# A change to a kernel

A Trainium2 kernel in Tile for eight cores. Each change is traced through the code before it is run; then its result is given, and at the end why.

## The inputs

From the reference program:

~~~python
kernel_name = 'mk_flamingo_gated_d1_seqx_r4_434a43'
~~~

The reference program's inputs, by name, type and shape, before any split over the cores:

~~~text
x: bfloat16 [2, 1024, 256]
ctx_1024: bfloat16 [2, 64, 256]
mask_1x1xSxS2_fk1: bfloat16 [1, 1, 1024, 64]
g_xattn: bfloat16 [1]
g_ffn: bfloat16 [1]
L0_xattn_Wq: bfloat16 [256, 256]
L0_xattn_bq: bfloat16 [256]
L0_xattn_Wk: bfloat16 [256, 256]
L0_xattn_bk: bfloat16 [256]
L0_xattn_Wv: bfloat16 [256, 256]
L0_xattn_bv: bfloat16 [256]
L0_xattn_Wo: bfloat16 [256, 256]
L0_xattn_bo: bfloat16 [256]
L0_ffn_W_fc: bfloat16 [1024, 256]
L0_ffn_b_fc: bfloat16 [1024]
L0_ffn_A_fc: bfloat16 [16, 256]
L0_ffn_B_fc: bfloat16 [1024, 16]
L0_ffn_W_proj: bfloat16 [256, 1024]
L0_ffn_b_proj: bfloat16 [256]
L0_ffn_A_proj: bfloat16 [16, 1024]
L0_ffn_B_proj: bfloat16 [256, 16]
~~~

## The kernel

This version passes the check below.

~~~python
import numpy as np
import ml_dtypes
import concourse.bass as bass
import concourse.tile as tile
from concourse import mybir
from concourse.libnrt import get_dma_mask_from_physical
from concourse.replica_groups import logical_to_physical_core_id, CoreAddress
BF = mybir.dt.bfloat16
F16 = mybir.dt.float16
F32 = mybir.dt.float32
ACTF = mybir.ActivationFunctionType
ALU = mybir.AluOpType
AX = mybir.AxisListType
ET = mybir.EngineType
MAGIC = 1536.0
NEG4 = -4.0e9
SEQ = ("core_b", "hbm")
def input_shard_spec():
    return {
        "x": ("core_a", SEQ, None),
        "ctx_1024": ("core_a", None, None),
        "mask_1x1xSxS2_fk1": (None, None, SEQ, None),
    }
def _consts():
    p = np.arange(128)
    ident = np.eye(128, dtype=np.float32)
    gmask = p[:, None] // 16 == np.arange(8)[None, :]
    hmask = (p[:, None] % 64) // 16 == np.arange(4)[None, :]
    return np.concatenate([ident, gmask, hmask], 1).astype(ml_dtypes.bfloat16)
def kernel(tc: tile.TileContext, ins: dict, outs: list) -> None:
    nc = tc.nc
    ins = {k: v[tuple(slice(None) for _ in v.shape)] for k, v in ins.items()}
    out = outs[0][:, :, :].flatten_outer_dims()
    cnp = _consts()
    cdram = nc.inline_tensor(cnp, name="kconst")
    with (
        tc.sbuf_pool(name="sb", bufs=1) as sb,
        tc.psum_pool(name="psa", bufs=6) as psa,
        tc.psum_pool(name="psb", bufs=2) as psb,
    ):
        _n = [0]
        def S(shape, dt, name):
            return sb.tile(shape, dt, name=name)
        def bank(pool, tag, shape, dt):
            _n[0] += 1
            full = pool.tile([128, 512 if dt == F32 else 1024], dt, name=f"{tag}{_n[0]}", tag=tag)
            n = int(np.prod(shape[1:]))
            ap = full[0 : shape[0], 0:n]
            if len(shape) == 3:
                ap = ap.rearrange("p (a b) -> p a b", a=shape[1])
            return ap
        def PA(shape=(128, 512), dt=F32):
            return bank(psa, "pa", shape, dt)
        def PP(shape=(128, 512), dt=F32):
            return bank(psb, "pp", shape, dt)
        def mm(out_, lhsT, rhs, start=False, stop=False):
            nc.tensor.matmul(out_, lhsT, rhs, start=start, stop=stop)
        const = S([128, cnp.shape[1]], BF, "const")
        x_sb = S([128, 2, 256], BF, "x_sb")
        ctx = S([128, 256], BF, "ctx")
        mask = S([128, 2, 64], BF, "mask")
        wq = S([128, 2, 256], BF, "wq")
        wk = S([128, 2, 256], BF, "wk")
        wv = S([128, 2, 256], BF, "wv")
        wo = S([128, 2, 256], BF, "wo")
        wf = S([128, 8, 256], BF, "wf")
        wp = S([128, 2, 1024], BF, "wp")
        wsh = S([128, 2, 256], BF, "wsh")
        every = S([2, 8], BF, "every")
        bq = S([128, 128], BF, "bq")
        bk = S([128, 128], BF, "bk")
        bv = S([128, 256], BF, "bv")
        bo = S([128, 256], BF, "bo")
        bf = S([128, 128], BF, "bf")
        bp = S([128, 256], BF, "bp")
        af = S([128, 256], BF, "af")
        bfc = S([128, 8, 16], BF, "bfc")
        ap_ = S([128, 1024], BF, "ap")
        bpj = S([128, 2, 16], BF, "bpj")
        gates = S([128, 2], BF, "gates")
        ones = S([128, 128], BF, "ones")
        warm = S([128, 512], BF, "warm")
        eps = S([128, 1], F32, "eps")
        vb = S([128, 8, 34], BF, "vb")
        bpm = S([128, 2, 128], BF, "bpm")
        qm = S([128, 4, 256], BF, "qm")
        km = S([128, 4, 4, 64], BF, "km")
        ctxT = S([128, 2, 2, 64], BF, "ctxT")
        id16 = S([128, 128], F16, "id16")
        tg = S([128, 2], F32, "tg")
        ident = const[:, 0:128]
        gmask = const[:, 128:136]
        hmask = const[:, 136:140]
        w2 = lambda n: ins[n].rearrange("(h p) o -> p h o", p=128)
        row = lambda n: ins[n].rearrange("(a o) -> a o", a=1)
        hp = lambda n: ins[n].rearrange("(h p) -> h p", p=128)
        nc.scalar.preload_act_table_set("natural_log_exp_and_others")
        nc.vector.memset(warm[:], 0.0)
        nc.vector.memset(bk[:], 0.0)
        nc.vector.memset(bq[:], 0.0)
        nc.vector.memset(ctx[64:128, :], 0.0)
        nc.vector.memset(bv[:], 0.0)
        nc.vector.memset(eps[:], 1e-5)
        nc.vector.memset(ones[:], 1.0)
        nc.vector.memset(vb[:], 0.0)
        nc.vector.memset(vb[0:64, :, 32:33], 1.0)
        nc.vector.memset(vb[64:128, :, 33:34], 1.0)
        nc.vector.memset(bo[:], 0.0)
        nc.vector.memset(ap_[:], 0.0)
        nc.vector.memset(bpm[:], 0.0)
        nc.vector.memset(bf[:], 0.0)
        nc.vector.memset(bp[:], 0.0)
        nc.sync.dma_start(x_sb[:], ins["x"][0].rearrange("(t p) d -> p t d", p=128))
        nc.scalar.dma_start(const[:], cdram[:, :])
        nc.sync.dma_start(ctx[0:64, :], ins["ctx_1024"][0])
        pid = nc.sync.partition_id()
        nc.scalar.dma_start(wk[:], w2("L0_xattn_Wk"))
        nc.scalar.dma_start(wq[:], w2("L0_xattn_Wq"))
        m0 = ins["mask_1x1xSxS2_fk1"][0, 0].rearrange("(t p) k -> p t k", p=128)
        nc.scalar.dma_start(mask[:], m0)
        nc.sync.dma_start(wsh[:, 0, :], ins["L0_ffn_W_fc"][bass.ds(pid * 128, 128), :])
        nc.sync.dma_start(
            wsh[:, 1, :], ins["L0_ffn_W_proj"][bass.ds(pid * 32, 32), :].rearrange("r (a c) -> r a c", a=4)
        )
        nc.sync.dma_start(wv[:], w2("L0_xattn_Wv"))
        nc.sync.dma_start(wf[:], ins["L0_ffn_W_fc"].rearrange("(b p) i -> p b i", p=128))
        nc.sync.dma_start(bo[0:1, :], row("L0_xattn_bo"))
        nc.sync.dma_start(wo[:], w2("L0_xattn_Wo"))
        nc.sync.dma_start(wp[:], ins["L0_ffn_W_proj"].rearrange("(b p) f -> p b f", p=128))
        nc.sync.dma_start(ap_[0:32, :], ins["L0_ffn_A_proj"].unsqueeze(0).to_broadcast([2, 16, 1024]))
        nc.sync.dma_start(bp[0:1, :], row("L0_ffn_b_proj"))
        nc.sync.dma_start(bf[0:8, :], ins["L0_ffn_b_fc"].rearrange("(b p) -> b p", p=128))
        res = {}
        fsc = {}
        def layernorm(src, t, tag):
            st = S([128, 6], F32, f"st{tag}{t}")
            mv = S([128, 2], F32, f"mv{tag}{t}")
            rs = S([128, 1], F32, f"rs{tag}{t}")
            xn = S([128, 256], BF, f"xn{tag}{t}")
            nc.vector.bn_stats(st[:], src)
            yield
            nc.vector.bn_aggr(mv[:], st[:])
            nc.scalar.activation(rs[:], mv[:, 1:2], ACTF.Ln, bias=eps[:])
            yield
            res["ln", t] = nc.scalar.activation(rs[:], rs[:], ACTF.Exp, scale=-0.5)
            yield
            nc.vector.tensor_scalar(xn[:], src, mv[:, 0:1], rs[:], op0=ALU.subtract, op1=ALU.mult)
            pt = PA((128, 2, 128), BF)
            for h in range(2):
                nc.tensor.transpose(pt[:, h, :], xn[:, h * 128 : (h + 1) * 128], ident)
            yield
            xT = S([128, 2, 128], BF, f"xT{tag}{t}")
            if tag == "a":
                nc.scalar.copy(xT[:], pt)
            else:
                nc.vector.tensor_scalar(xT[:], pt, fsc["f"][0], None, op0=ALU.mult)
            res[tag, t] = xT
            yield
        def keys():
            pc = PA((128, 2, 128), BF)
            for h in range(2):
                nc.tensor.transpose(pc[:, h, :], ctx[:, h * 128 : (h + 1) * 128], ident)
            yield
            nc.vector.tensor_copy(ctxT[:], pc[:, :, 0:64].unsqueeze(2).to_broadcast([128, 2, 2, 64]))
            yield
            pk3 = PA((128, 2, 64))
            mm(pk3, bk[:], ident[:, 0:2].unsqueeze(2).to_broadcast([128, 2, 64]), start=True)
            for h in range(2):
                for c in range(2):
                    mm(pk3[:, h], wk[:, c, h * 128 : (h + 1) * 128], ctxT[:, c, 0, :], stop=(h == 1 and c == 1))
            yield
            for q in range(2):
                b = 64 * q
                nc.vector.tensor_tensor(
                    km[b : b + 64, q::2],
                    pk3[b : b + 64].unsqueeze(2).to_broadcast([64, 2, 4, 64]),
                    hmask[b : b + 64].unsqueeze(1).unsqueeze(3).to_broadcast([64, 2, 4, 64]),
                    op=ALU.mult,
                )
                yield
        def neg_block(base, gs):
            nc.vector.tensor_scalar(
                km[base : base + 64, gs::2],
                ident[base : base + 64, base : base + 64].unsqueeze(1).unsqueeze(1).to_broadcast([64, 2, 4, 64]),
                NEG4, None, op0=ALU.mult,
            )
        def maskrows():
            pm = PA((128, 2, 128), BF)
            for t in range(2):
                for b in (0, 64):
                    nc.tensor.transpose(pm[b : b + 64, t, :], mask[:, t], ident)
            yield
            for t in range(2):
                for base, gs in ((64, 0), (0, 1)):
                    nc.scalar.copy(
                        qm[base : base + 64, gs::2, t * 128 : (t + 1) * 128],
                        pm[base : base + 64, t].unsqueeze(1).to_broadcast([64, 2, 128]),
                    )
                yield
        def values():
            pv = PA((128, 256))
            mm(pv, ones[:], bv[:], start=True)
            for c in range(2):
                mm(pv, ctxT[:, c].rearrange("p a k -> p (a k)"), wv[:, c, :], stop=(c == 1))
            yield
            for q in range(2):
                b = 64 * q
                nc.scalar.copy(
                    vb[b : b + 64, :, 16 * q : 16 * q + 16],
                    pv[b : b + 64].rearrange("p (j q d) -> p j q d", q=2, d=16)[:, :, q, :],
                )
            yield
        def tanh_gates():
            nc.scalar.activation(tg[:], gates[:], ACTF.Exp, scale=2.0)
            yield
            nc.vector.tensor_scalar(tg[:], tg[:], 1.0, None, op0=ALU.add)
            yield
            nc.vector.reciprocal(tg[:], tg[:])
            yield
            nc.vector.tensor_scalar(tg[:], tg[:], -2.0, 1.0, op0=ALU.mult, op1=ALU.add)
            yield
        def attention(t):
            tok = slice(t * 128, (t + 1) * 128)
            yield from layernorm(x_sb[:, t, :], t, "a")
            xT = res["a", t]
            pq3 = PA((128, 2, 128))
            mm(pq3, bq[:], ident[:, 0:2].unsqueeze(2).to_broadcast([128, 2, 128]), start=True)
            for h in range(2):
                for c in range(2):
                    mm(pq3[:, h], wq[:, c, h * 128 : (h + 1) * 128], xT[:, c, :], stop=(h == 1 and c == 1))
            yield
            nc.scalar.copy(qm[64:128, 1::2, tok], pq3[64:128])
            nc.vector.tensor_copy(qm[0:64, 0::2, tok], pq3[0:64])
            yield
            nm = S([128, 16], BF, f"nm{t}")
            pT = S([128, 8, 128], BF, f"pT{t}")
            pst = {}
            for c in range(2):
                ps = PA()
                for g2 in range(2):
                    g = 2 * c + g2
                    mm(
                        ps[:, g2 * 256 : (g2 + 1) * 256], qm[:, g, tok], km[:, g].rearrange("p a k -> p (a k)"),
                        start=(g2 == 0), stop=(g2 == 1),
                    )
                nc.vector.tensor_reduce(
                    nm[:, c * 8 : (c + 1) * 8], ps.rearrange("p (h k) -> p h k", k=64),
                    axis=AX.X, op=ALU.max, negate=True,
                )
                pst[c] = PA()
                for j in range(4):
                    mm(
                        pst[c][:, j * 128 : (j + 1) * 128],
                        km[:, 2 * c + j // 2, 2 * (j % 2) : 2 * (j % 2) + 2].rearrange("p a k -> p (a k)"),
                        qm[:, 2 * c + j // 2, tok], start=(j == 0),
                    )
                yield
            po = PA((128, 8, 34))
            for c in range(2):
                for j in range(4):
                    for q in range(2):
                        h0 = c * 8 + 2 * j + q
                        mm(
                            pst[c][64 * q : 64 * q + 64, j * 128 : (j + 1) * 128],
                            nm[:, h0 : h0 + 1].to_broadcast([128, 64]), ident, stop=(j == 3),
                        )
                nc.scalar.activation(
                    pT[:, c * 4 : (c + 1) * 4, :], pst[c].rearrange("p (j q) -> p j q", j=4), ACTF.Exp, scale=0.25
                )
                yield
            for j in range(8):
                mm(po[:, j], pT[:, j, :], vb[:, j, :], start=(j == 0), stop=(j == 7))
            rc = S([128, 8, 2], F32, f"rc{t}")
            nc.vector.reciprocal(rc[:], po[:, :, 32:34])
            yield
            at = S([128, 256], BF, f"at{t}")
            nc.vector.tensor_tensor(
                at[:].rearrange("p (j q d) -> p j q d", q=2, d=16),
                po[:, :, 0:32].rearrange("p j (q d) -> p j q d", q=2),
                rc[:].unsqueeze(3).to_broadcast([128, 8, 2, 16]), op=ALU.mult,
            )
            yield
            pw = PA((128, 256))
            mm(pw, ones[:], bo[:], start=True)
            pt = PA((128, 2, 128), BF)
            for h in range(2):
                nc.tensor.transpose(pt[:, h, :], at[:, h * 128 : (h + 1) * 128], ident)
            aT = S([128, 2, 128], BF, f"aT{t}")
            nc.scalar.copy(aT[:], pt)
            yield
            for h in range(2):
                mm(pw, aT[:, h, :], wo[:, h, :], stop=(h == 1))
            x1t = S([128, 256], F32, f"x1{t}")
            res["x1", t] = x1t
            nc.vector.scalar_tensor_tensor(x1t[:], pw, tg[:, 0:1], x_sb[:, t, :], op0=ALU.mult, op1=ALU.add)
            yield
            yield from layernorm(x1t[:], t, "b")
        def absmax():
            am = S([128, 2], BF, "am")
            nc.vector.tensor_reduce(am[:], wsh[:], axis=AX.X, op=ALU.max, apply_absolute_value=True)
            yield
            p1 = PP((2, 128), BF)
            nc.tensor.transpose(p1, am[:], ident)
            yield
            m1 = S([2, 1], BF, "m1")
            nc.vector.tensor_reduce(m1[:], p1, axis=AX.X, op=ALU.max)
            with tc.collective(replica_groups=[list(range(8))], shared_outs=[every[:]], sems=1) as cc:
                (sem,) = cc.sems
                ev = every[:].unsqueeze(2)
                cc.remote_dma_broadcast_einops(ev, m1[:], remote_sem=sem, repeat="R p f -> S p R f")
                cc.wait_inc(sem, 16, acquire=[every[:]])
            yield
        def scales():
            dg = S([2, 2, 8], BF, "dg")
            nc.vector.tensor_tensor(
                dg[:], every[:].unsqueeze(1).to_broadcast([2, 2, 8]),
                ident[0:2, 0:2].unsqueeze(2).to_broadcast([2, 2, 8]), op=ALU.mult,
            )
            p2 = PP((128, 2, 8))
            mm(p2, ones[0:2, :], dg[:], start=True, stop=True)
            yield
            wmax = S([128, 2], F32, "wmax")
            sc = S([128, 2], F32, "sc")
            inv = S([128, 2], F32, "inv")
            inv2 = S([128, 2], F32, "inv2")
            nc.vector.tensor_reduce(wmax[:], p2, axis=AX.X, op=ALU.max)
            yield
            nc.vector.tensor_scalar(sc[:], wmax[:], 1.0 / 127.0, None, op0=ALU.mult)
            yield
            nc.vector.reciprocal(inv[:], sc[:])
            yield
            nc.vector.tensor_scalar(inv2[:], inv[:], 2.0, None, op0=ALU.mult)
            for k, tag in enumerate("fp"):
                fsc[tag] = tuple(v[:, k : k + 1] for v in (sc, inv, inv2))
            yield
        def evacuate(eng, dst, src):
            if eng:
                nc.scalar.activation(dst, src, ACTF.Copy, bias=-MAGIC)
            else:
                nc.vector.tensor_scalar(dst, src, -MAGIC, None, op0=ALU.add)
        wfT = S([128, 2, 1024], BF, "wfT")
        wpT = S([128, 8, 256], BF, "wpT")
        btm = S([128, 8, 128], BF, "btm")
        pbt = S([128, 128], BF, "pbt")
        pbp = S([32, 128], BF, "pbp")
        gmf = S([32, 2], F32, "gmf")
        afs = S([128, 256], BF, "afs")
        q16 = S([128, 8, 256], F16, "q16")
        p16 = S([128, 2, 1024], F16, "p16")
        tgp = S([128, 1], F32, "tgp")
        bps = S([128, 256], BF, "bps")
        def lora():
            p = PP((128, 128), BF)
            nc.tensor.transpose(p, bfc[:].rearrange("p b r -> p (b r)"), ident)
            yield
            nc.scalar.copy(pbt[:], p)
            nc.gpsimd.tensor_tensor(
                btm[:], pbt[:].unsqueeze(1).to_broadcast([128, 8, 128]),
                gmask.unsqueeze(2).to_broadcast([128, 8, 128]), op=ALU.mult,
            )
            yield
            p = PP((32, 128), BF)
            nc.tensor.transpose(p, bpj[:].rearrange("p b r -> p (b r)"), ident)
            yield
            nc.scalar.copy(pbp[:], p)
            nc.gpsimd.tensor_copy(gmf[:], gmask[0:32, 0:2])
            yield
        def scaled_small():
            psc, pinv, pinv2 = fsc["p"]
            nc.gpsimd.tensor_scalar(afs[:], af[:], fsc["f"][2], 0.0, op0=ALU.mult, op1=ALU.add)
            for u in range(2):
                d = p16[:, :, 512 * u : 512 * u + 512]
                nc.gpsimd.tensor_scalar(d, wp[:, :, 512 * u : 512 * u + 512], pinv, MAGIC, op0=ALU.mult, op1=ALU.add)
            for ob in range(2):
                nc.gpsimd.tensor_scalar(
                    bpm[0:32, ob, :], pbp[:], pinv2[0:32], gmf[:, ob : ob + 1], op0=ALU.mult, op1=ALU.mult
                )
            nc.gpsimd.tensor_scalar(bps[:], bp[:], pinv, 0.0, op0=ALU.mult, op1=ALU.add)
            yield
            nc.vector.tensor_tensor(tgp[:], psc, tg[:, 1:2], op=ALU.mult)
            yield
        def prep_f():
            sc, inv, inv2 = fsc["f"]
            for u in range(2):
                d = q16[:, 4 * u : 4 * u + 4]
                nc.vector.tensor_scalar(d, wf[:, 4 * u : 4 * u + 4], inv, MAGIC, op0=ALU.mult, op1=ALU.add)
                yield
                nc.vector.tensor_scalar(d, d, MAGIC + 127, MAGIC - 128, op0=ALU.min, op1=ALU.max)
                yield
            for u in range(2):
                for ih in range(2):
                    pw = PP()
                    mm(
                        pw, afs[:, ih * 128 : (ih + 1) * 128],
                        btm[:, 4 * u : 4 * u + 4].rearrange("p b q -> p (b q)"), start=True,
                    )
                    for b in range(4):
                        mm(
                            pw[:, b * 128 : (b + 1) * 128], q16[:, 4 * u + b, ih * 128 : (ih + 1) * 128], id16[:],
                            stop=(b == 3),
                        )
                    yield
                    evacuate(u == 0 or ih == 0, wfT[:, ih, u * 512 : (u + 1) * 512], pw)
                    yield
        def prep_p():
            for u in range(2):
                d = p16[:, :, 512 * u : 512 * u + 512]
                nc.vector.tensor_scalar(d, d, MAGIC + 127, MAGIC - 128, op0=ALU.min, op1=ALU.max)
                yield
            for u in range(4):
                pw = PP()
                for b in range(2):
                    fb = 2 * u + b
                    for ob in range(2):
                        mm(
                            pw[:, b * 256 + ob * 128 : b * 256 + (ob + 1) * 128],
                            p16[:, ob, fb * 128 : (fb + 1) * 128], id16[:], start=(b == 0 and ob == 0),
                        )
                for b in range(2):
                    fb = 2 * u + b
                    mm(
                        pw[:, b * 256 : (b + 1) * 256], ap_[:, fb * 128 : (fb + 1) * 128],
                        bpm[:].rearrange("p b q -> p (b q)"), stop=(b == 1),
                    )
                yield
                evacuate(u % 2, wpT[:, 2 * u : 2 * u + 2, :].rearrange("p b o -> p (b o)"), pw)
                yield
        ot = {}
        def ffn(t):
            gT = S([128, 8, 128], BF, f"gT{t}")
            for c in range(2):
                ph = PA()
                mm(
                    ph.rearrange("p (b q) -> p b q", b=4), bf[:],
                    ident[:, 4 * c : 4 * c + 4].unsqueeze(2).to_broadcast([128, 4, 128]), start=True,
                )
                for b in range(4):
                    fb = 4 * c + b
                    for ih in range(2):
                        mm(
                            ph[:, b * 128 : (b + 1) * 128], wfT[:, ih, fb * 128 : (fb + 1) * 128],
                            res["b", t][:, ih, :], stop=(b == 3 and ih == 1),
                        )
                nc.scalar.activation(
                    gT[:, c * 4 : (c + 1) * 4, :], ph.rearrange("p (b q) -> p b q", b=4), ACTF.Gelu
                )
                yield
            py = PA((128, 256))
            mm(py, ones[:], bps[:], start=True)
            for fb in range(8):
                mm(py, gT[:, fb, :], wpT[:, fb, :], stop=(fb == 7))
            o = S([128, 256], BF, f"o{t}")
            nc.vector.scalar_tensor_tensor(o[:], py, tgp[:], res["x1", t][:], op0=ALU.mult, op1=ALU.add)
            ot[t] = o
            yield
        pwarm = PA()
        def heat(n):
            for _ in range(n):
                mm(pwarm, warm[:, 0:128], warm[:], start=True, stop=True)
        class Steps:
            def __init__(self, gen):
                self.gen, self.done = gen, 0
            def __call__(self, upto):
                while self.done < upto:
                    next(self.gen)
                    self.done += 1
        with tc.manual_schedule(engines={ET.PE, ET.Activation, ET.DVE, ET.Pool}):
            for t, n in ((bk, "k"), (bq, "q")):
                nc.gpsimd.dma_start(t[0:2, :], hp(f"L0_xattn_b{n}"))
            nc.gpsimd.dma_start(bfc[:], ins["L0_ffn_B_fc"].rearrange("(b p) r -> p b r", p=128))
            nc.gpsimd.dma_start(bv[0:1, :], row("L0_xattn_bv"))
            nc.gpsimd.dma_start(bpj[:], ins["L0_ffn_B_proj"].rearrange("(b p) r -> p b r", p=128))
            nc.gpsimd.dma_start(gates[:, 0:1], row("g_xattn").to_broadcast([128, 1]))
            nc.gpsimd.dma_start(gates[:, 1:2], row("g_ffn").to_broadcast([128, 1]))
            nc.gpsimd.dma_start(af[:], ins["L0_ffn_A_fc"].unsqueeze(0).to_broadcast([8, 16, 256]))
            a0, a1 = Steps(attention(0)), Steps(attention(1))
            ky, mk, vl, gt = Steps(keys()), Steps(maskrows()), Steps(values()), Steps(tanh_gates())
            lo, ab, sl = Steps(lora()), Steps(absmax()), Steps(scales())
            ss, wfp, wpp = Steps(scaled_small()), Steps(prep_f()), Steps(prep_p())
            f0, f1 = Steps(ffn(0)), Steps(ffn(1))
            heat(6)
            a0(1), a1(1)
            ky(1)
            a0(2), a1(2)
            a0(3), a1(3)
            neg_block(64, 0)
            ky(2)
            heat(1)
            ky(3)
            a0(4), a1(4)
            neg_block(0, 1)
            ky(4)
            a0(5)
            mk(1)
            a0(6)
            a1(5)
            mk(2)
            a0(7)
            ky(5)
            a1(6)
            lo(1)
            mk(3)
            a1(7)
            lo(2)
            ab(1)
            a0(8)
            a0(9)
            ab(2)
            a1(8)
            ab(3)
            vl(2)
            a0(10)
            nc.vector.tensor_copy(id16[:], ident)
            gt(1)
            a1(9)
            a0(11)
            lo(4)
            gt(4)
            sl(1)
            a1(10)
            a0(12)
            a1(11)
            sl(2)
            a0(13)
            sl(5)
            ss(2)
            wfp(1)
            a0(14)
            a1(12)
            wfp(2)
            a1(13)
            wfp(3)
            a0(15)
            wfp(5)
            a1(14)
            wfp(6)
            a0(16)
            wfp(7)
            a1(15)
            a0(17)
            wfp(8)
            a0(18), a1(16)
            wpp(1)
            wfp(9)
            a1(17)
            wfp(10)
            a1(18)
            a0(19)
            wfp(11)
            a1(19)
            a0(20)
            wpp(3)
            a1(20)
            wfp(12)
            wpp(4)
            wpp(5)
            f0(1)
            wpp(7)
            f0(2)
            wpp(9)
            f1(1)
            wpp(10)
            f1(2)
            f0(3)
            f1(3)
        recv = [S([128, 7, 256], BF, f"recv{t}") for t in range(2)]
        orow = out.rearrange("(r t p) d -> t p r d", t=2, p=128)
        with tc.collective(
            replica_groups=[list(range(8))], shared_outs=[recv[0][:], recv[1][:]], sems=2
        ) as cc:
            for arm in tc.SwitchCoreId([ET.Pool, ET.SP], n=128):
                r = arm.logical % 8
                base = arm.logical - r
                phys = [logical_to_physical_core_id(base + k, arm.node_id_4) for k in range(8)]
                if r:
                    dst = CoreAddress.from_physical(phys[0])
                    for t in range(2):
                        cc.remote_dma(
                            recv[t][:, r - 1, :], ot[t][:], remote_sem=cc.sems[t], pid=dst.pnc,
                            routing_id=dst.rid, dma_engine_mask=get_dma_mask_from_physical(phys[r], phys[0]),
                        )
                else:
                    cc.wait_entry_barrier(synchronizes=[recv[0][:], recv[1][:]])
                    inc = sum(get_dma_mask_from_physical(p, phys[0]).bit_count() for p in phys[1:])
                    for t in range(2):
                        cc.wait_inc(cc.sems[t], inc, acquire=[recv[t][:]])
                        nc.sync.dma_start(orow[t, :, 0, :], ot[t][:])
                        nc.sync.dma_start(orow[t, :, 1:8, :], recv[t][:])
~~~

## The check

Each version is built for the chip and then run in the instruction-level simulator with its race detector on. The run must end, and the outputs must be finite and agree with the reference within bounds. A version can fail by a data race, a semaphore race, a deadlock, NaN or inf, wrong values, a read of memory that it has not written, or a refusal by the build. The simulator fills memory that was never written with NaN and refuses most reads of bytes that still belong to an earlier tile. Tile gives a tile its slot at its first write; tiles of one tag take their slots in the order in which the code first writes them, while other ready work may be reordered; a deadlock over slots is found when the kernel is built.

## Change 1, to the kernel above

~~~diff
--- before.py
+++ after.py
@@ -83,8 +83,8 @@
         eps = S([128, 1], F32, "eps")
         vb = S([128, 8, 34], BF, "vb")
         bpm = S([128, 2, 128], BF, "bpm")
-        qm = S([128, 4, 256], BF, "qm")
-        km = S([128, 4, 4, 64], BF, "km")
+        qm = [S([128, 2, 256], BF, f"qm{q}") for q in range(2)]
+        km = [S([128, 2, 4, 64], BF, f"km{q}") for q in range(2)]
         ctxT = S([128, 2, 2, 64], BF, "ctxT")
         id16 = S([128, 128], F16, "id16")
         tg = S([128, 2], F32, "tg")
@@ -172,15 +172,15 @@
             for q in range(2):
                 b = 64 * q
                 nc.vector.tensor_tensor(
-                    km[b : b + 64, q::2],
+                    km[q][b : b + 64],
                     pk3[b : b + 64].unsqueeze(2).to_broadcast([64, 2, 4, 64]),
                     hmask[b : b + 64].unsqueeze(1).unsqueeze(3).to_broadcast([64, 2, 4, 64]),
                     op=ALU.mult,
                 )
                 yield
-        def neg_block(base, gs):
+        def neg_block(base, q):
             nc.vector.tensor_scalar(
-                km[base : base + 64, gs::2],
+                km[q][base : base + 64],
                 ident[base : base + 64, base : base + 64].unsqueeze(1).unsqueeze(1).to_broadcast([64, 2, 4, 64]),
                 NEG4, None, op0=ALU.mult,
             )
@@ -191,14 +191,14 @@
                     nc.tensor.transpose(pm[b : b + 64, t, :], mask[:, t], ident)
             yield
             for t in range(2):
-                for base, gs in ((64, 0), (0, 1)):
+                for base, q in ((64, 0), (0, 1)):
                     nc.scalar.copy(
-                        qm[base : base + 64, gs::2, t * 128 : (t + 1) * 128],
+                        qm[q][base : base + 64, :, t * 128 : (t + 1) * 128],
                         pm[base : base + 64, t].unsqueeze(1).to_broadcast([64, 2, 128]),
                     )
                 yield
         def values():
-            pv = PA((128, 256))
+            pv = PP((128, 256))
             mm(pv, ones[:], bv[:], start=True)
             for c in range(2):
                 mm(pv, ctxT[:, c].rearrange("p a k -> p (a k)"), wv[:, c, :], stop=(c == 1))
@@ -229,19 +229,18 @@
                 for c in range(2):
                     mm(pq3[:, h], wq[:, c, h * 128 : (h + 1) * 128], xT[:, c, :], stop=(h == 1 and c == 1))
             yield
-            nc.scalar.copy(qm[64:128, 1::2, tok], pq3[64:128])
-            nc.vector.tensor_copy(qm[0:64, 0::2, tok], pq3[0:64])
+            nc.scalar.copy(qm[1][64:128, :, tok], pq3[64:128])
+            (nc.vector.tensor_copy if t == 0 else nc.scalar.copy)(qm[0][0:64, :, tok], pq3[0:64])
             yield
             nm = S([128, 16], BF, f"nm{t}")
             pT = S([128, 8, 128], BF, f"pT{t}")
             pst = {}
             for c in range(2):
                 ps = PA()
-                for g2 in range(2):
-                    g = 2 * c + g2
+                for q in range(2):
                     mm(
-                        ps[:, g2 * 256 : (g2 + 1) * 256], qm[:, g, tok], km[:, g].rearrange("p a k -> p (a k)"),
-                        start=(g2 == 0), stop=(g2 == 1),
+                        ps[:, q * 256 : (q + 1) * 256], qm[q][:, c, tok], km[q][:, c].rearrange("p a k -> p (a k)"),
+                        start=(q == 0), stop=(q == 1),
                     )
                 nc.vector.tensor_reduce(
                     nm[:, c * 8 : (c + 1) * 8], ps.rearrange("p (h k) -> p h k", k=64),
@@ -251,8 +250,8 @@
                 for j in range(4):
                     mm(
                         pst[c][:, j * 128 : (j + 1) * 128],
-                        km[:, 2 * c + j // 2, 2 * (j % 2) : 2 * (j % 2) + 2].rearrange("p a k -> p (a k)"),
-                        qm[:, 2 * c + j // 2, tok], start=(j == 0),
+                        km[j // 2][:, c, 2 * (j % 2) : 2 * (j % 2) + 2].rearrange("p a k -> p (a k)"),
+                        qm[j // 2][:, c, tok], start=(j == 0),
                     )
                 yield
             po = PA((128, 8, 34))
@@ -334,7 +333,7 @@
                 fsc[tag] = tuple(v[:, k : k + 1] for v in (sc, inv, inv2))
             yield
         def evacuate(eng, dst, src):
-            if eng:
+            if eng == "A":
                 nc.scalar.activation(dst, src, ACTF.Copy, bias=-MAGIC)
             else:
                 nc.vector.tensor_scalar(dst, src, -MAGIC, None, op0=ALU.add)
@@ -400,7 +399,7 @@
                             stop=(b == 3),
                         )
                     yield
-                    evacuate(u == 0 or ih == 0, wfT[:, ih, u * 512 : (u + 1) * 512], pw)
+                    evacuate("ADAA"[2 * u + ih], wfT[:, ih, u * 512 : (u + 1) * 512], pw)
                     yield
         def prep_p():
             for u in range(2):
@@ -423,7 +422,7 @@
                         bpm[:].rearrange("p b q -> p (b q)"), stop=(b == 1),
                     )
                 yield
-                evacuate(u % 2, wpT[:, 2 * u : 2 * u + 2, :].rearrange("p b o -> p (b o)"), pw)
+                evacuate("DADA"[u], wpT[:, 2 * u : 2 * u + 2, :].rearrange("p b o -> p (b o)"), pw)
                 yield
         ot = {}
         def ffn(t):
@@ -489,41 +488,44 @@
             ky(3)
             a0(4), a1(4)
             neg_block(0, 1)
-            ky(4)
+            ky(5)
             a0(5)
+            a1(5)
+            lo(2)
             mk(1)
             a0(6)
-            a1(5)
             mk(2)
             a0(7)
-            ky(5)
             a1(6)
-            lo(1)
             mk(3)
             a1(7)
-            lo(2)
             ab(1)
             a0(8)
+            ab(2)
             a0(9)
-            ab(2)
+            ab(3)
+            lo(3)
             a1(8)
-            ab(3)
+            gt(1)
             vl(2)
             a0(10)
-            nc.vector.tensor_copy(id16[:], ident)
-            gt(1)
+            gt(2)
             a1(9)
             a0(11)
-            lo(4)
-            gt(4)
             sl(1)
             a1(10)
+            gt(3)
+            sl(2)
             a0(12)
             a1(11)
-            sl(2)
+            sl(3)
+            gt(4)
+            sl(4)
             a0(13)
             sl(5)
+            lo(4)
             ss(2)
+            nc.vector.tensor_copy(id16[:], ident)
             wfp(1)
             a0(14)
             a1(12)
@@ -539,26 +541,29 @@
             a1(15)
             a0(17)
             wfp(8)
+            wfp(9)
             a0(18), a1(16)
-            wpp(1)
-            wfp(9)
             a1(17)
             wfp(10)
             a1(18)
             a0(19)
+            wpp(1)
+            a1(19)
             wfp(11)
-            a1(19)
             a0(20)
             wpp(3)
+            wfp(12)
             a1(20)
-            wfp(12)
+            wpp(2)
+            wpp(5)
             wpp(4)
-            wpp(5)
             f0(1)
+            wpp(6)
+            f0(2)
             wpp(7)
-            f0(2)
             wpp(9)
             f1(1)
+            wpp(8)
             wpp(10)
             f1(2)
             f0(3)
~~~

### Trace

**1. The diff, hunk by hunk.**
- `qm` and `km` each become a list of two tiles: `qm[q]` is [128, 2, 256], `km[q]` is [128, 2, 4, 64].
- `keys`, `neg_block` and `maskrows` write `km[q]` and `qm[q]`.
- `values` takes `pv` from tag "pp" (2 slots) instead of "pa" (6 slots).
- `attention` writes and reads the split tiles; for t=1 the second query copy moves from DVE to ACT.
- `evacuate` takes a letter; prep_f uses "ADAA", prep_p "DADA".
- The schedule hunks move `ky`, `lo`, `ab`, `gt`, `sl`, `vl`, the `id16` copy, `wfp` and `wpp`.

**2. Indices of the split tiles.** The old group was g = 2c + g2, and writers used `q::2`, so q = g % 2 and c = g // 2. The score matmul now reads `qm[q][:, c, tok]` against `km[q][:, c]`: c=0,q=0 was g=0; c=0,q=1 was g=1; c=1,q=1 was g=3. For the transposed scores, j=0,1 read `km[0]` and j=2,3 read `km[1]`, matching 2c + j//2. With j=3, c=1 the head slice is 2:4 of `km[1][:, 1]`, formerly of g=3. Each `ps` half is 4·64 = 256 columns, so the bank is still exactly filled. The matmul flags are unchanged.

**3. Is every byte of the four tiles written before its first read?** `km[0][0:64]` comes from `keys` with q=0, `km[0][64:128]` from `neg_block(64, 0)`. `km[1][64:128]` comes from q=1 and `km[1][0:64]` from `neg_block(0, 1)`. `qm[0][0:64]` and `qm[1][64:128]` come from `pq3`; `qm[0][64:128]` and `qm[1][0:64]` come from `maskrows`. By `a0(8)`, `ky(5)`, both `neg_block` calls, `mk(3)` and `a0(7)` have been issued; `a1(7)` precedes `a1(8)`. `S` passes distinct names, `qm0` and `qm1`, as the `recv` list also does, so they are four live tiles. The total size is unchanged.

**4. Operands.** `nc.scalar.copy(qm[0][0:64, :, tok], pq3[0:64])` goes PSUM to SBUF on ACT, which may read PSUM. At t=1 both readers of that bank are on one engine; at t=0 ACT and DVE both read it, and Tile serialises two engines in one bank. The shapes are [64, 2, 128] on both sides.

**5. Evacuation letters.** 2u + ih runs 0..3, giving A, D, A, A; u runs 0..3, giving D, A, D, A. Both branches subtract MAGIC, so only the engine changes.

**6. "pa" slots.** `pwarm` ends at `heat(1)`; `pc` ends at `ky(2)`. `pk3` and the two LN transposes are live together, three tiles, and end at `ky(5)`, `a0(5)`, `a1(5)`. Then `pm` with one `pq3` makes two. From `a0(8)`: `pst00`; after `a0(9)`: `pst00`, `pst01`; at `a1(8)`: a `ps` plus three `pst`, four in all. `a0(10)` frees `pst00` before `a1(9)`, and `a0(11)` frees `pst01`. Six slots suffice.

**7. "pp" slots, the early part.** First writes in order: the `bfc` transpose (`lo(2)`, also read there by `scalar.copy(pbt)`), `p1` (`ab(2)`), the `bpj` transpose (`lo(3)`), `pv` (`vl(2)`), `p2` (`sl(1)`).
`p1` is last read by the `m1` reduction in `ab(3)`, before `lo(3)`. At `lo(3)` the pool is empty, so `bpj` takes a slot. At `vl(2)`, `pv` takes the other, and its two ACT copies come in the same call.

**8. Can `p2` at `sl(1)` get a slot?** The `bpj` tile is still live: its reader, `nc.scalar.copy(pbp[:], p)`, is issued only at `lo(4)`, after `sl(5)`. If `p2` had to take that slot, PE would wait for an ACT copy standing behind `a0(11)`'s and `a1(11)`'s Exp. The latter waits for PE work issued after `p2`, so PE and ACT would form a cycle.
But the second slot belongs to `pv`, whose last accessors are the `vb` copies in `vl(2)`, before `a0(10)`. Tile allocates from a free pool after releases, not by fixed rotation, so `p2` takes the released slot of `pv`. Those copies wait only for the `pv` matmuls, issued earlier on PE. There is no cycle, on the stated free-pool allocation; this is the tightest point.

**9. "pp" slots, the late part.** `sl(2)` frees `p2` and `lo(4)` frees `bpj`. `wfp(5)/(6)`, `(7)/(8)` write and evacuate in pairs. `wfp(9)` opens the third, evacuated at `wfp(10)`. `wfp(11)` opens the fourth; `wpp(3)` opens a second live one. `wfp(12)` frees the former. `wpp(2)` is a no-op since `done` is 3. `wpp(5)` evacuates the u=0 bank and opens u=1. `wpp(4)` is a no-op. `wpp(6)` evacuates; `wpp(7)` opens u=2; `wpp(9)` evacuates it and opens u=3; `wpp(8)` is a no-op; `wpp(10)` evacuates. At most two are live.

**10. Values moved across their producers?** `id16` is now copied just before `wfp(1)`; the first reader is `wfp(5)`. `tg` is finished by `gt(4)`, before `ss(2)` (`tgp`) and `a0(15)`. `pbp` and `gmf` come at `lo(4)`, before `ss(2)`. `fsc` is filled at `sl(5)`, before `ss(2)`, `wfp(1)` and `a0(20)`. `vb` is written at `vl(2)`, before `a0(12)`. `btm` from `lo(2)` precedes `wfp(5)`. `afs` and `p16` come from `ss(2)`, before `wfp(5)` and `wpp(1)`.
`wfT` is complete at `wfp(12)`, before `f0(1)`; `wpT` at `wpp(10)`, before `f0(3)`. `res["b", t]` is set at `a0(20)` and `a1(20)`, before the two ffn calls.

**11. The broadcast.** `ab(3)` moves earlier, after `ab(2)`. For its data, its send depends only on `m1`, hence on `wsh`, loaded by SP. No core's data for the send depends on another core's arrival, so peers cannot wait in a ring over it. `sl(1)` follows `ab(3)`, and the `every` wait keeps `acquire=[every[:]]`. The count of 16 is untouched.
On Pool, `btm` now sits ahead of the collective but needs only `bfc` (loaded from Pool's own earlier DMA) and `const`, so it blocks nothing cyclically.

**12. Weighing.** No index, producer or operand fault was found. The riskiest new access is the write of `p2` into a two-slot tag while the `bpj` tile stays live; the `vb` copies inside `vl(2)`, which end `pv`, close it under free-pool allocation. A remaining doubt is a slot deadlock if allocation were rotating. The forecast is a pass.

Verdict before the run: it passes the check (chance of passing: 83 in 100).

### Result

The version passed the check.

## Why change 1 passed

A near version read memory that it had not written, or went out of bounds:

~~~text
concourse.bass_interp.WorkerFailure: Worker process crashed during simulation: 1 (exit code 1), 2 (exit code 1), 3 (exit code 1), 4 (exit code 1), 5 (exit code 1), 6 (exit code 1), 7 (exit code 1), 8 (exit code 1)
Worker 1 raised RuntimeError: Attempt to read data for sbuf tensor pbp_176 (id: 45) accessed memory that's uninitialized
(The other workers' errors are in this exception's `raised`, and on stderr.)
~~~

From that version to this one:

~~~diff
--- before.py
+++ after.py
@@ -524,4 +524,5 @@
             a0(13)
             sl(5)
+            lo(4)
             ss(2)
             nc.vector.tensor_copy(id16[:], ident)
@@ -531,5 +532,4 @@
             wfp(2)
             a1(13)
-            lo(4)
             wfp(3)
             a0(15)
~~~

The easiest place to break is the `lo(4)` moved late in the schedule. `lo(4)` runs `nc.scalar.copy(pbp[:], p)` and the `gmf` copy. The first step of `ss(2)` runs a Pool `tensor_scalar` that reads `pbp[:]` with `gmf[:, ob : ob + 1]`. The passing order `sl(5)`, `lo(4)`, `ss(2)` writes both tiles first, so the tracked dependency makes Pool wait for the ACT write.

The near version issued `lo(4)` after `a1(13)`, behind `ss(2)`. Tile derives dependencies from traced order, so the early read had no writer to wait for, and the later copy could only be ordered after it. The message names this tile: "sbuf tensor pbp_176 ... accessed memory that's uninitialized". `gmf` is written in the same step and would likely have been met too, but the message names only `pbp`.

The second risk is the two-slot "pp" tag. The late `lo(4)` keeps the `bpj` transpose live across `sl(1)`, where `p2` needs a slot. `values` has taken the other for `pv`, and `vl(2)` issues its matmuls and both `vb` copies before `sl(1)`, so that slot comes free. The build accepted this. The split `qm` and `km` tiles keep g = 2c + q, with both halves of all four tiles written before the first scores.

On a chip. No chip run of this version is shown, and a pass in the simulator leaves that open.

The trace in hindsight. The forecast was right. Step 10 decided it: "`pbp` and `gmf` come at `lo(4)`, before `ss(2)`" is the line the near version broke, though step 12 ranked the `p2` slot as riskier.

Step 1 lists `vl` among the moved calls, but `vl(2)` keeps its place between `a1(8)` and `a0(10)`; the list leaves out `a1(5)`, `a1(19)` and `f0(2)`, which do move.

Step 8, "Those copies wait only for the `pv` matmuls": they also follow the VectorE memsets of `vb` and stand behind `gt(1)`'s Exp on ACT; no cycle results.

Step 11, "depends only on `m1`, hence on `wsh`": `m1` also depends on `ident`, from the `const` load, through the transpose in `absmax`. "`btm` now sits ahead of the collective": the earlier kernel already had `lo(2)` before `ab(1)`.

Step 12's doubt about a slot deadlock is settled for this schedule, since the build accepted it.

To carry over. When a hand-ordered schedule of generator steps is reshuffled, list for each moved step the tiles it writes and confirm that it is still issued before the first step that reads them, since Tile cannot order a read after a write traced later.
